# A change to a kernel

A Trainium2 kernel in raw Bass. Each change is traced through the code before it is run; then its result is given, and at the end why.

## The inputs

From the reference program:

~~~python
kernel_name = 'mk_adj_resnorm_d1_adj_r2_a04717'
_drawn_inputs = setup_inputs
def setup_inputs(seed: int=0):
    np.random.seed(seed)
    _w = jnp.asarray
    def _rec_inputs():
        import jax
        import jax.numpy as jnp
        _gk = jax.random.key(seed)
        x = -0.0005207 + 1.001 * jax.random.normal(jax.random.fold_in(_gk, 1), (8192, 128), jnp.float32)
        _w = (1.0 + jnp.arange(8192, dtype=jnp.float32)) ** (-0.5)
        _w = _w / _w.mean()
        _pij = jnp.clip(0.000244141 * _w[:, None] * _w[None, :], 0.0, 1.0)
        _a = jax.random.uniform(jax.random.fold_in(_gk, 2), (8192, 8192)) < _pij
        _a = jnp.logical_or(_a, jnp.eye(8192, dtype=bool))
        _af = _a.astype(jnp.float32)
        _af = _af * jax.random.uniform(jax.random.fold_in(_gk, 3), (8192, 8192), jnp.float32, 0.05, 1)
        adj = _af
        return (x, adj)
    x, adj = _rec_inputs()
    def _L0_gnn_setup():
        import jax, jax.numpy as jnp
        import numpy as np
        N, DIM = (8192, 128)
        def _gru_cell(x, h, W_ih, W_hh, b_ih, b_hh):
            gi = x @ W_ih.T + b_ih
            gh = h @ W_hh.T + b_hh
            i_r, i_z, i_n = jnp.split(gi, 3, axis=-1)
            h_r, h_z, h_n = jnp.split(gh, 3, axis=-1)
            r = jax.nn.sigmoid(i_r + h_r)
            z = jax.nn.sigmoid(i_z + h_z)
            n = jnp.tanh(i_n + r * h_n)
            return (1.0 - z) * n + z * h
        key = jax.random.key(seed)
        ks = jax.random.split(key, 8)
        states = jax.random.normal(ks[0], (N, DIM), dtype=jnp.float32)
        adj = jax.random.uniform(ks[1], (N, N), dtype=jnp.float32)
        s = 1.0 / np.sqrt(DIM)
        W_msg = jax.random.uniform(ks[2], (DIM, DIM), minval=-s, maxval=s, dtype=jnp.float32)
        b_msg = jax.random.uniform(ks[3], (DIM,), minval=-s, maxval=s, dtype=jnp.float32)
        W_ih = jax.random.uniform(ks[4], (3 * DIM, DIM), minval=-s, maxval=s, dtype=jnp.float32)
        W_hh = jax.random.uniform(ks[5], (3 * DIM, DIM), minval=-s, maxval=s, dtype=jnp.float32)
        b_ih = jax.random.uniform(ks[6], (3 * DIM,), minval=-s, maxval=s, dtype=jnp.float32)
        b_hh = jax.random.uniform(ks[7], (3 * DIM,), minval=-s, maxval=s, dtype=jnp.float32)
        return {'states': states, 'adj': adj, 'W_msg': W_msg, 'b_msg': b_msg, 'W_ih': W_ih, 'W_hh': W_hh, 'b_ih': b_ih, 'b_hh': b_hh}
    _L0_gnn_all = _L0_gnn_setup()
    _L0_gnn_in = {k: v for k, v in _L0_gnn_all.items() if k in ('W_msg', 'b_msg', 'W_ih', 'W_hh', 'b_ih', 'b_hh')}
    del _L0_gnn_all
    return {'x': x, 'adj': adj, 'L0_gnn_W_msg': _L0_gnn_in['W_msg'], 'L0_gnn_b_msg': _L0_gnn_in['b_msg'], 'L0_gnn_W_ih': _L0_gnn_in['W_ih'], 'L0_gnn_W_hh': _L0_gnn_in['W_hh'], 'L0_gnn_b_ih': _L0_gnn_in['b_ih'], 'L0_gnn_b_hh': _L0_gnn_in['b_hh']}
def setup_inputs(seed=0):
    import zlib
    import numpy as np
    out = dict(_drawn_inputs(seed))
    spreads = {}
    factors = {'L0_gnn_b_msg': 8.0, 'L0_gnn_b_ih': 3.106, 'L0_gnn_b_hh': 4.993}
    for name, (base, spread) in spreads.items():
        noise = np.random.default_rng([zlib.crc32(name.encode()), seed]).standard_normal(out[name].shape)
        drawn = base * np.exp(spread * noise) if base else spread * noise
        out[name] = jnp.asarray(drawn.astype(out[name].dtype))
    for name, factor in factors.items():
        out[name] = (out[name] * factor).astype(out[name].dtype)
    return out
~~~

## The kernel

This version passes the check below. Parts that the changes do not touch are left out, as marked.

~~~python
import concourse.bass as bass
from concourse import mybir
from contextlib import ExitStack
def gated_graph_layer(nc, x, adj, w_msg, b_msg, w_ih, w_hh, b_ih, b_hh, out):
    fp32 = mybir.dt.float32
    f32r = mybir.dt.float32r
    ALU = mybir.AluOpType
    ACT = mybir.ActivationFunctionType
    LANES = 32
    P = 128
    QUADS = P // LANES
    N, D = x.shape
    SPAN = N // QUADS
    BLOCKS = SPAN // LANES
    PER = 4
    SPLIT = PER - 1
    TILES = BLOCKS // PER
    ROWS = PER * P
    GROUPS = ROWS // LANES
    CHUNKS = 4
    QUARTERS = 4
    PIECES = BLOCKS // PER
    PIECES_CHUNK = PIECES // CHUNKS
    COLS = PIECES_CHUNK * PER * LANES
    RAW = 2
    RING = 4
# ... lines 27 to 33 stand in the diff
    WIDTH = ROWS // HALVES
    KEEP_MSG = 6
    KEEP_SUM = 8
    VE_QUADS = (0, 1)
    ACT_QUADS = (2, 3)
# ... lines 39 to 43 left out
    out_v = out.rearrange("(t p h) d -> t p h d", h=QUADS, t=TILES)
    def chunk_count(t, q):
        return CHUNK_INC * (CHUNKS // RAW * t + q // RAW + (1 if q % RAW else 0))
    def end_quad(h):
        return end_rows[h // 2][:, h * D:(h + 1) * D]
    def part(c):
# ... lines 50 to 59 stand in the diff
        return (SPLIT, SPLIT - 1, SPLIT, 2)[s % PER]
    def vector_blocks(s):
        return range(pool_blocks(s), split_blocks(s))
    def ve_lows(s):
        return sum(len(vector_blocks(k)) for k in range(s)) if s >= 0 else ve_lows(s + PIECES) - VE_TILE
    VE_TILE = sum(len(vector_blocks(k)) for k in range(PIECES))
    ctx = ExitStack()
    with ctx:
        def sb(name, shape, dt=fp32):
            return ctx.enter_context(nc.sbuf_tensor(name, shape, dt))
        def bank(name):
            return ctx.enter_context(nc.psum_tensor(name, [P, ROWS], fp32))
        def sem(name):
            return ctx.enter_context(nc.semaphore(name))
        raw = sb("raw", [P, RAW, GROUPS, COLS])
        turned = sb("turned", [P, RING, PER, ROWS])
        highs = [sb(f"high{k}", [P, split_blocks(PER - HALVES + k) * ROWS], f32r) for k in range(HALVES)]
        lows_of = [sb(f"low{k}", [P, split_blocks(PER - HALVES + k) * ROWS], f32r) for k in range(HALVES)]
        x_high = sb("x_high", [P, TILES, SPLIT * D], f32r)
        x_low = sb("x_low", [P, TILES, SPLIT * D], f32r)
        x_whole = sb("x_whole", [P, QUARTERS, SPLIT, D])
        x_high_last = sb("x_high_last", [P, QUARTERS, D], f32r)
# ... lines 82 to 88 stand in the diff
        state_high = sb("state_high", [P, ROWS], f32r)
        state_low = sb("state_low", [P, ROWS], f32r)
        msg_high, msg_low = state_high, state_low
        end_high, end_low = highs[0][:, 0:ROWS], lows_of[0][:, 0:ROWS]
        end_r, end_n, end_z = (turned[:, 0, k, :] for k in range(3))
# ... lines 94 to 96 left out
        rstd = sb("rstd", [P, QUADS])
        var_eps = sb("var_eps", [P, QUADS])
        four_eps = sb("four_eps", [P, QUADS])
        zero = sb("zero", [P, QUADS])
        waited = sb("waited", [P, 1])
# ... lines 102 to 116 stand in the diff
        ps_r = bank("ps_r")
# ... lines 118 to 136 stand in the diff
        high_copied = sem("high_copied")
        ve_low_done = sem("ve_low_done")
        high_used = sem("high_used")
        piece_used = sem("piece_used")
        ident_done = sem("ident_done")
        consts_done = sem("consts_done")
        w_turned = sem("w_turned")
        w_done = sem("w_done")
# ... lines 145 to 156 stand in the diff
        r_mm = sem("r_mm")
        z_mm = sem("z_mm")
        n_mm = sem("n_mm")
# ... lines 160 to 176 left out
        normed = sem("normed")
        normed_ve = sem("normed_ve")
        stored = sem("stored")
        block = ctx.enter_context(nc.Block())
        @block.sync
        def _(sp):
            def load_x(q):
                for h in SP_BANDS:
                    sp.dma_start(x_stage[LANES * h:LANES * (h + 1), x_blocks(q), :],
                                 x_v[h, :, x_blocks(q), :]).then_inc(x_in[q], 16)
            def load_half(k):
                cols = slice(k * HALF, (k + 1) * HALF)
# ... lines 189 to 199 stand in the diff
                    sp.dma_start(raw[LANES * h:LANES * (h + 1), slot, :, :],
                                 adj_v[h, t, :, :, q * COLS:(q + 1) * COLS]).then_inc(raw_in[slot], 16)
            def next_chunk(t, q):
                sp.wait_ge(piece_turned, PIECES * t + PIECES_CHUNK * (q - RAW + 1))
                load_chunk(t, q)
            def load_rows(t):
                if not isinstance(t, int) or t:
                    sp.wait_ge(state_turned, t)
                sp.dma_start(rows[:, :, :], rows_v[t]).then_inc(rows_in, 16)
# ... lines 209 to 232 stand in the diff
                next_chunk(1, q)
                if q == 0:
                    load_rows(1)
            with sp.Fori(2, TILES) as t:
                for q in range(CHUNKS):
                    if q == 2:
                        store(t - 2)
                    next_chunk(t, q)
# ... lines 241 to 265 stand in the diff
                    if k % (PIECES_CHUNK // HALVES) == 0:
# ... lines 267 to 274 stand in the diff
                    if vector_blocks(s - RING):
                        ve.wait_ge(ve_low_done, VE_TILE * t + ve_lows(s - RING + 1))
                src = raw[:, q % RAW, :, k * PER * LANES:(k + 1) * PER * LANES]
                dst = turned[:, s % RING, :, :].rearrange("p b (g c) -> p g b c", c=LANES)
                nc.vector.transpose(dst, src).then_inc(piece_turned, 1)
            def subtract_low(t, s, b, first):
                done = VE_TILE * t + ve_lows(s) + b - pool_blocks(s)
                ve.wait_ge(high_copied, done + 1)
                if not first or s >= HALVES:
                    ve.wait_ge(piece_used, PIECES * t + s - HALVES + 1)
                nc.vector.tensor_tensor(lows_of[s % HALVES][:, b * ROWS:(b + 1) * ROWS], turned[:, s % RING, b, :],
                                        ps_high[:, :], ALU.subtract).then_inc(ve_low_done, 1)
            def lows(t, s, first):
                for back in range(LAG, LAG + 2):
# ... lines 289 to 292 left out
                    for b in vector_blocks(piece):
                        if b - pool_blocks(piece) == back - LAG:
                            subtract_low(tile, piece, b, first and k >= 0)
            def early(t, s):
                if s == 15:
                    ve.wait_ge(state_high_done, t + 1)
# ... lines 299 to 305 stand in the diff
                if s == 9:
                    ve.wait_ge(r_done, u + 1)
                    if not isinstance(u, int) or u:
                        ve.wait_ge(stored, 16 * u)
                    nc.vector.scalar_tensor_tensor(mixed, ps_r[:, :], 1.0, half_hn,
                                                   ALU.add, ALU.mult).then_inc(gated, 1)
                if s == 10:
                    ve.wait_ge(gated, u + 1)
                    ve.wait_ge(n_mm, u + 1)
                    nc.vector.tensor_tensor(mixed, ps_n[:, :], mixed, ALU.add).then_inc(cand_in, 1)
                if s == 11:
                    ve.wait_ge(z_done, u + 1)
                    nc.vector.scalar_tensor_tensor(ps_h[:, :], tanh_z, 3.0, ps_h[:, :],
                                                   ALU.add, ALU.mult).then_inc(state_scaled, 1)
                    ve.wait_ge(cand_done, u + 1)
                    nc.vector.scalar_tensor_tensor(mixed, tanh_z, 1.0, ps_n[:, :],
                                                   ALU.subtract, ALU.mult).then_inc(cand_scaled, 1)
                    ve.wait_ge(state_scaled, u + 1)
                    ve.wait_ge(cand_scaled, u + 1)
                    nc.vector.tensor_tensor(mixed, ps_h[:, :], mixed, ALU.subtract).then_inc(total_done, 1)
                if s == 14:
                    ve.wait_ge(sum_turned, u + 1)
                    for h in range(QUADS):
                        nc.vector.bn_stats(stats[:, h, :], ps_m[:, h * D:(h + 1) * D]).then_inc(stats_done, 1)
                    ve.wait_ge(stats_done, QUADS * (u + 1))
                    nc.vector.tensor_copy(waited[:, :], zero[:, 0:1])
# ... lines 332 to 340 stand in the diff
                    ve.wait_ge(msg_high_done, TILES + c)
                    nc.vector.tensor_tensor(end_low[:, part(c)], agg[:, part(c)], end_high[:, part(c)].bitcast(fp32),
                                            ALU.subtract).then_inc(msg_done, 1)
                ve.wait_ge(stored, 16 * LAST)
                ve.wait_ge(hn_done, TILES)
                for c in range(HALVES):
                    ve.wait_ge(r_done, TILES + c)
                    nc.vector.scalar_tensor_tensor(mixed[:, part(c)], end_r[:, part(c)], 1.0, half_hn[:, part(c)],
                                                   ALU.add, ALU.mult).then_inc(gated, 1)
                for c in range(HALVES):
                    ve.wait_ge(n_mm, TILES)
                    ve.wait_ge(gated, TILES + c)
                    nc.vector.tensor_tensor(mixed[:, part(c)], ps_n[:, part(c)], mixed[:, part(c)],
                                            ALU.add).then_inc(cand_in, 1)
# ... lines 355 to 362 left out
                for c in range(HALVES):
                    ve.wait_ge(state_scaled, TILES + c)
                    ve.wait_ge(cand_scaled, TILES + c)
                    nc.vector.tensor_tensor(mixed[:, part(c)], ps_h[:, part(c)], mixed[:, part(c)],
                                            ALU.subtract).then_inc(total_done, 1)
# ... lines 368 to 371 left out
                ve.wait_ge(stats_done, QUADS * TILES)
                nc.vector.tensor_copy(waited[:, :], zero[:, 0:1])
                for h in range(QUADS):
                    nc.vector.bn_aggr(moments[:, h, :], stats[:, h, :]).then_inc(moments_done, 1)
                ve.wait_ge(moments_done, QUADS * TILES)
                ve.wait_ge(rstd_done, TILES)
                for h in VE_QUADS:
# ... lines 379 to 405 stand in the diff
                    turn(t, s, False)
                    lows(t, s, False)
                    gru(t - 1, s)
                    early(t, s)
            for s in range(PIECES - LAG, PIECES):
# ... lines 411 to 414 left out
        def _(act):
            def load_x(q):
                for h in ACT_BANDS:
                    act.dma_start(x_stage[LANES * h:LANES * (h + 1), x_blocks(q), :],
                                  x_v[h, :, x_blocks(q), :]).then_inc(x_in[q], 16)
            def load_half(k):
                cols = slice(k * HALF, (k + 1) * HALF)
# ... lines 422 to 432 stand in the diff
                    act.dma_start(raw[LANES * h:LANES * (h + 1), slot, :, :],
                                  adj_v[h, t, :, :, q * COLS:(q + 1) * COLS]).then_inc(raw_in[slot], 16)
            def next_chunk(t, s, last):
                q, k = divmod(s, PIECES_CHUNK)
                if k == PIECES_CHUNK - 1:
                    act.wait_ge(piece_turned, PIECES * t + s + 1)
# ... lines 439 to 442 left out
            def round_high(t, s, first):
                act.wait_ge(piece_turned, PIECES * t + s + 1)
                if not first or s >= HALVES:
                    act.wait_ge(high_used, PIECES * t + s - HALVES + 1)
# ... lines 447 to 453 left out
            def copy_high(t, s, b, first):
# ... lines 455 to 458 left out
                nc.scalar.activation(ps_high[:, :], highs[s % HALVES][:, b * ROWS:(b + 1) * ROWS].bitcast(fp32),
                                     ACT.Copy).then_inc(high_copied, 1)
            def copy_highs(t, s, first):
                for back in range(2):
# ... lines 463 to 466 left out
                    for b in vector_blocks(piece):
                        if b - pool_blocks(piece) == back:
                            copy_high(tile, piece, b, first and k >= 0)
            def early(t, s):
                if s == 13:
                    act.wait_ge(state_turned, t + 1)
# ... lines 473 to 488 stand in the diff
                    act.wait_ge(r_mm, u + 1)
                    nc.scalar.activation(ps_r[:, :], ps_r[:, :], ACT.Tanh, bias=half_bias[:, 0:1],
                                         scale=0.5).then_inc(r_done, 1)
                if s == 9:
                    act.wait_ge(z_mm, u + 1)
                    act.wait_ge(gated, u + 1)
                    nc.scalar.activation(tanh_z, ps_z[:, :], ACT.Tanh, bias=half_bias[:, 1:2],
                                         scale=0.5).then_inc(z_done, 1)
                    act.wait_ge(cand_in, u + 1)
                    nc.scalar.activation(ps_n[:, :], mixed, ACT.Tanh,
                                         bias=bias[:, B_IN:B_IN + 1]).then_inc(cand_done, 1)
                if s == 15:
                    act.wait_ge(shift_done, u + 1)
                    for h in range(QUADS):
# ... lines 503 to 518 stand in the diff
                    nc.scalar.activation(end_r[:, part(c)], ps_r[:, part(c)], ACT.Tanh, bias=half_bias[:, 0:1],
                                         scale=0.5).then_inc(r_done, 1)
                act.wait_ge(z_mm, TILES)
                for c in range(HALVES):
                    nc.scalar.activation(end_z[:, part(c)], ps_z[:, part(c)], ACT.Tanh, bias=half_bias[:, 1:2],
                                         scale=0.5).then_inc(z_done, 1)
                for c in range(HALVES):
                    act.wait_ge(cand_in, TILES + c)
                    nc.scalar.activation(end_n[:, part(c)], mixed[:, part(c)], ACT.Tanh,
                                         bias=bias[:, B_IN:B_IN + 1]).then_inc(cand_done, 1)
                act.wait_ge(shift_done, TILES)
# ... lines 530 to 565 stand in the diff
                    for s in range(PIECES):
                        next_chunk(t, s, False)
# ... lines 568 to 580 left out
        def _(pool):
            nc.gpsimd.memset(ident[:, :], 0.0).then_inc(ident_done, 1)
            pool.wait_ge(ident_done, 1)
            nc.gpsimd.affine_select(out=ident[:, :], in_=ident[:, :], compare_op=ALU.not_equal, fill=1.0, base=0,
                                    pattern=[[-1, P]], channel_multiplier=1).then_inc(ident_done, 1)
            def subtract_low(t, s, first):
                pool.wait_ge(high_done, PIECES * t + s + 1)
                if not first or s >= HALVES:
                    pool.wait_ge(piece_used, PIECES * t + s - HALVES + 1)
                n = pool_blocks(s) * ROWS
                nc.gpsimd.tensor_tensor(lows_of[s % HALVES][:, 0:n],
# ... lines 592 to 605 stand in the diff
                    nc.gpsimd.tensor_tensor(var_eps[:, :], moments[:, :, 1], four_eps[:, :],
                                            ALU.add).then_inc(var_done, 1)
                    nc.gpsimd.tensor_tensor(minus_mean[:, :], zero[:, :], moments[:, :, 0],
                                            ALU.subtract).then_inc(mean_done, 1)
# ... lines 610 to 614 left out
                    nc.gpsimd.tensor_tensor(shift[:, :], minus_mean[:, :], rstd[:, :],
                                            ALU.mult).then_inc(shift_done, 1)
            def last_norm():
                pool.wait_ge(moments_done, QUADS * TILES)
                nc.gpsimd.tensor_tensor(var_eps[:, :], moments[:, :, 1], four_eps[:, :],
                                        ALU.add).then_inc(var_done, 1)
# ... lines 621 to 623 left out
                nc.gpsimd.tensor_tensor(minus_mean[:, :], zero[:, :], moments[:, :, 0],
                                        ALU.subtract).then_inc(mean_done, 1)
                pool.wait_ge(rstd_done, TILES)
# ... lines 627 to 635 stand in the diff
            with pool.Fori(1, TILES) as t:
                for s in range(PIECES):
# ... lines 638 to 641 left out
        def _(pe):
            def x_block(blocks, last, s, b):
                return last[:, s // PER, :] if b == SPLIT else blocks[:, s, b * D:(b + 1) * D]
# ... lines 645 to 659 stand in the diff
                    nc.tensor.matmul(ps[:, :], x_whole[:, s // PER, s % PER, :], turned[:, s % RING, SPLIT, :],
                                     start=start, stop=False)
                pe.wait_ge(high_done, PIECES * t + s + 1)
                for b in range(split_blocks(s)):
                    rhs = highs[s % HALVES][:, b * ROWS:(b + 1) * ROWS]
                    nc.tensor.matmul(ps[:, :], x_block(x_low, x_low_last, s, b), rhs, start=False, stop=False)
                    last = nc.tensor.matmul(ps[:, :], x_block(x_high, x_high_last, s, b), rhs, start=False, stop=False)
                last.then_inc(high_used, 1)
            def low_products(t, s, odd):
                ps = sums[odd]
                stop = s == PIECES - 1
                n = split_blocks(s)
                pe.wait_ge(low_done, PIECES * t + s + 1)
                for b in range(n):
                    if b in vector_blocks(s):
                        pe.wait_ge(ve_low_done, VE_TILE * t + ve_lows(s) + b - pool_blocks(s) + 1)
                    last = nc.tensor.matmul(ps[:, :], x_block(x_high, x_high_last, s, b),
# ... lines 677 to 683 left out
            def early(t, s):
                if s == 10:
# ... lines 686 to 689 left out
                    for h in range(QUADS):
                        cols = ps_h[:, :].rearrange("d (p h) -> d h p", h=QUADS)[:, h, :]
                        last = nc.tensor.transpose(cols, rows[:, h, :], ident[:, :])
                    last.then_inc(state_turned, 1)
# ... lines 694 to 698 left out
                if s == 15:
                    if not isinstance(t, int) or t:
                        pe.wait_ge(z_done, t)
                    in_halves(ps_z, W_HZ, state_high, state_low, True, False)
            def gru(u, s):
                if s == 0:
# ... lines 705 to 715 stand in the diff
                if s == 6:
                    in_halves(ps_z, W_IZ, msg_high, msg_low, False, True).then_inc(z_mm, 1)
                    pe.wait_ge(hn_done, u + 1)
# ... lines 719 to 724 stand in the diff
                    last.then_inc(sum_turned, 1)
            def keep_busy(n):
# ... lines 727 to 737 stand in the diff
                keep_busy(KEEP_MSG)
                pe.wait_ge(msg_done, TILES + 1)
                in_halves(ps_r, W_IR, end_high, end_low, False, True).then_inc(r_mm, 1)
                in_halves(ps_z, W_IZ, end_high, end_low, False, True).then_inc(z_mm, 1)
                pe.wait_ge(hn_done, TILES)
                in_halves(ps_n, W_IN, end_high, end_low, True, True).then_inc(n_mm, 1)
                keep_busy(KEEP_SUM)
                pe.wait_ge(total_done, TILES + 1)
                for h in range(QUADS):
                    cols = mixed.rearrange("d (p h) -> d h p", h=QUADS)[:, h, :]
# ... lines 748 to 771 stand in the diff
                    products(t, s, odd, False)
                    low_products(t - 1, PIECES - 1, 1 - odd) if s == 0 else low_products(t, s - 1, odd)
# ... lines 774 to 797 left out
~~~

## The check

Each version is built for the chip and then run in the instruction-level simulator with its race detector on. The run must end, and the outputs must be finite and agree with the reference within bounds. A version can fail by a data race, a semaphore race, a deadlock, NaN or inf, wrong values, a read of memory that it has not written, or a refusal by the build. The simulator fills memory that was never written with NaN and refuses most reads of bytes that still belong to an earlier tile.

## Change 1, to the kernel above

~~~diff
--- before.py
+++ after.py
@@ -27,7 +27,7 @@
     HALVES = 2
     CHUNK_INC = 16 * QUADS
     HALF = COLS // 2
-    WARM_UP = 10
+    FOLD_BANKS = 3
     EPS = 1e-5
     LAG = 2
     LAST = TILES - 1
@@ -50,10 +50,6 @@
         return slice(c * WIDTH, (c + 1) * WIDTH)
     def x_blocks(q):
         return slice(q * BLOCKS // QUARTERS, (q + 1) * BLOCKS // QUARTERS)
-    def x_tiles(q):
-        return slice(q * TILES // QUARTERS, (q + 1) * TILES // QUARTERS)
-    def low_by_vector(q):
-        return q % 2 == 1
     def split_blocks(s):
         return PER if s % PER == PER - 1 else SPLIT
     def pool_blocks(s):
@@ -82,7 +78,6 @@
         x_low_last = sb("x_low_last", [P, QUARTERS, D], f32r)
         work = sb("work", [P, 3, ROWS])
         x_stage = raw[:, RAW // 2:, :, :].rearrange("p s g c -> p (s g c)").rearrange("p (b d) -> p b d", d=D)
-        x_split = x_stage.rearrange("p (t b) d -> p t (b d)", b=PER)
         agg, mixed, half_hn = (work[:, k, :] for k in range(3))
         tanh_z = half_hn
         y = mixed.rearrange("p (h d) -> p h d", d=D)
@@ -102,15 +97,15 @@
         minus_mean = sb("minus_mean", [P, QUADS])
         shift = sb("shift", [P, QUADS])
         minus_half = sb("minus_half", [P, QUADS])
-        staged = turned[:, RING - 1, :, :].rearrange("p b (k d) -> p (b k) d", d=D)
-        w_rows = staged[:, 0:7, :]
-        bias_rows = staged[0:7, 7, :]
+        w_rows = work.rearrange("p a (k d) -> p (a k) d", d=D)
+        bias_rows = w_rows[0:7, 7, :]
         w_msg_t = sb("w_msg_t", [P, D])
         w_high = sb("w_high", [P, 6, D], f32r)
         w_low = sb("w_low", [P, 6, D], f32r)
         ident = sb("ident", [P, P])
         bias = sb("bias", [P, 7])
-        half_bias = sb("half_bias", [P, 3])
+        half_each = sb("half_each", [P, 7])
+        half_bias = sb("half_bias", [P, 2])
         sums = (bank("ps_even"), bank("ps_odd"))
         ps_m = bank("ps_m")
         ps_h = bank("ps_h")
@@ -118,19 +113,23 @@
         ps_z = bank("ps_z")
         ps_n = bank("ps_n")
         ps_high = bank("ps_high")
-        end_msg = (ps_m, ps_high)
+        turned_banks = (ps_r, ps_z)
+        fold_banks = (ps_n, ps_high, ps_m)
         end_rows = (ps_m, ps_z)
-        W_IR, W_IZ, W_IN, W_HR, W_HZ, W_HN = range(6)
+        W_IR, W_IZ, W_IN, W_HR, W_HZ, W_HN, W_MSG = range(7)
         B_MSG, B_IR, B_IZ, B_IN, B_HR, B_HZ, B_HN = range(7)
         raw_in = [sem(f"raw_in{k}") for k in range(RAW)]
         x_in = [sem(f"x_in{k}") for k in range(QUARTERS)]
         w_in = sem("w_in")
-        x_whole_done = sem("x_whole_done")
+        w_msg_in = sem("w_msg_in")
+        w_msg_turned = sem("w_msg_turned")
+        w_msg_done = sem("w_msg_done")
+        x_turned = sem("x_turned")
+        xt_done = sem("xt_done")
+        x_folded = sem("x_folded")
         x_high_done = sem("x_high_done")
-        x_low_done_ve = sem("x_low_done_ve")
-        x_low_done_pool = sem("x_low_done_pool")
+        x_done = sem("x_done")
         half_in = [sem(f"half_in{k}") for k in range(HALVES)]
-        warmed = sem("warmed")
         piece_turned = sem("piece_turned")
         high_done = sem("high_done")
         low_done = sem("low_done")
@@ -145,12 +144,10 @@
         w_high_done = sem("w_high_done")
         w_low_done = sem("w_low_done")
         bias_done = sem("bias_done")
-        agg_done = sem("agg_done")
         rows_in = sem("rows_in")
         state_turned = sem("state_turned")
         state_high_done = sem("state_high_done")
         state_done = sem("state_done")
-        msg_mm = sem("msg_mm")
         relu_done = sem("relu_done")
         msg_high_done = sem("msg_high_done")
         msg_done = sem("msg_done")
@@ -189,11 +186,8 @@
                 for h in SP_BANDS:
                     sp.dma_start(raw[LANES * h:LANES * (h + 1), 0, :, cols],
                                  adj_v[h, 0, :, :, cols]).then_inc(half_in[k], 16)
-            def await_split():
-                sp.wait_ge(x_whole_done, QUARTERS)
-                sp.wait_ge(x_high_done, 2 * QUARTERS)
-                sp.wait_ge(x_low_done_ve, QUARTERS)
-                sp.wait_ge(x_low_done_pool, QUARTERS)
+            def await_turned():
+                sp.wait_ge(x_turned, PIECES)
             def load_chunk(t, q):
                 slot = q % RAW
                 for h in SP_BANDS:
@@ -209,24 +203,20 @@
             def store(u):
                 sp.wait_ge(normed, QUADS * (u + 1))
                 sp.dma_start(out_v[u], y).then_inc(stored, 16)
-            def store_quads():
-                for k in range(len(VE_QUADS)):
-                    sp.wait_ge(normed_ve, k + 1)
-                    sp.dma_start(out_v[LAST, :, VE_QUADS[k]], y[:, VE_QUADS[k], :]).then_inc(stored, 16)
-                    sp.wait_ge(normed, QUADS * LAST + k + 1)
-                    sp.dma_start(out_v[LAST, :, ACT_QUADS[k]], y[:, ACT_QUADS[k], :]).then_inc(stored, 16)
-            load_x(0)
-            load_x(1)
-            sp.dma_start(w_rows[:, 0, :], w_msg).then_inc(w_in, 16)
-            sp.dma_start(w_rows[:, 1:4, :], w_ih.rearrange("(k e) d -> e k d", e=P)).then_inc(w_in, 16)
-            sp.dma_start(bias_rows[1:4, :], b_ih.rearrange("(k e) -> k e", e=P)).then_inc(w_in, 16)
-            load_x(2)
-            load_x(3)
+            def store_pair():
+                sp.wait_ge(normed_ve, len(VE_QUADS))
+                sp.dma_start(out_v[LAST, :, VE_QUADS[0]:VE_QUADS[-1] + 1],
+                             y[:, VE_QUADS[0]:VE_QUADS[-1] + 1, :]).then_inc(stored, 16)
+            sp.dma_start(w_rows[:, W_MSG, :], w_msg).then_inc(w_msg_in, 16)
+            for q in range(QUARTERS):
+                load_x(q)
             load_half(0)
             load_half(1)
-            await_split()
+            await_turned()
             load_chunk(0, 1)
             load_rows(0)
+            sp.dma_start(w_rows[:, 0:3, :], w_ih.rearrange("(k e) d -> e k d", e=P)).then_inc(w_in, 16)
+            sp.dma_start(bias_rows[1:4, :], b_ih.rearrange("(k e) -> k e", e=P)).then_inc(w_in, 16)
             for q in range(RAW, CHUNKS):
                 next_chunk(0, q)
             for q in range(CHUNKS):
@@ -241,25 +231,20 @@
                     if q == 0:
                         load_rows(t)
             store(TILES - 2)
-            store_quads()
-            sp.wait_ge(stored, 16 * (TILES - 1 + QUADS))
+            store_pair()
+            sp.wait_ge(stored, 16 * (TILES - 1 + 2))
         @block.vector
         def _(ve):
-            def split_x(q):
-                ve.wait_ge(x_in[q], 16 * QUADS)
-                nc.vector.tensor_copy(x_high[:, x_tiles(q), :],
-                                      x_split[:, x_tiles(q), 0:SPLIT * D]).then_inc(x_high_done, 1)
-                last = (q + 1) * PER - 1
-                nc.vector.tensor_copy(x_high_last[:, q, :], x_split[:, last, SPLIT * D:]).then_inc(x_high_done, 1)
-                nc.vector.tensor_copy(x_whole[:, q, :, :],
-                                      x_split[:, last - SPLIT:last, SPLIT * D:]).then_inc(x_whole_done, 1)
-                if low_by_vector(q):
-                    ve.wait_ge(x_high_done, 2 * (q + 1))
-                    nc.vector.tensor_tensor(x_low_last[:, q, :], x_split[:, last, SPLIT * D:],
-                                            x_high_last[:, q, :].bitcast(fp32), ALU.subtract).then_inc(x_low_done_ve, 1)
-                    nc.vector.tensor_tensor(x_low[:, x_tiles(q), :], x_split[:, x_tiles(q), 0:SPLIT * D],
-                                            x_high[:, x_tiles(q), :].bitcast(fp32),
-                                            ALU.subtract).then_inc(x_low_done_ve, 1)
+            def split_low(s):
+                ps = fold_banks[s % FOLD_BANKS]
+                q, k = divmod(s, PER)
+                ve.wait_ge(x_high_done, s + 1)
+                nc.vector.tensor_tensor(x_low[:, s, :], ps[:, 0:SPLIT * D], x_high[:, s, :].bitcast(fp32), ALU.subtract)
+                if k == PER - 1:
+                    nc.vector.tensor_tensor(x_low_last[:, q, :], ps[:, SPLIT * D:], x_high_last[:, q, :].bitcast(fp32),
+                                            ALU.subtract).then_inc(x_done, 1)
+                else:
+                    nc.vector.tensor_copy(x_whole[:, q, k, :], ps[:, SPLIT * D:]).then_inc(x_done, 1)
             def turn(t, s, first):
                 q, k = divmod(s, PIECES_CHUNK)
                 if first and q == 0:
@@ -267,8 +252,8 @@
                         ve.wait_ge(half_in[k // (PIECES_CHUNK // HALVES)], CHUNK_INC)
                 elif k == 0:
                     ve.wait_ge(raw_in[q % RAW], chunk_count(t, q))
-                if first and s == RING - 1:
-                    ve.wait_ge(warmed, 1)
+                if first and s < RING:
+                    ve.wait_ge(x_folded, PER * (s + 1))
                 if not first or s >= RING:
                     ve.wait_ge(high_used, PIECES * t + s - RING + 1)
                     ve.wait_ge(low_done, PIECES * t + s - RING + 1)
@@ -299,7 +284,7 @@
                     nc.vector.tensor_tensor(state_low[:, :], ps_h[:, :], state_high[:, :].bitcast(fp32),
                                             ALU.subtract).then_inc(state_done, 1)
             def gru(u, s):
-                if s == 6:
+                if s == 5:
                     ve.wait_ge(msg_high_done, u + 1)
                     nc.vector.tensor_tensor(msg_low[:, :], ps_m[:, :], msg_high[:, :].bitcast(fp32),
                                             ALU.subtract).then_inc(msg_done, 1)
@@ -332,9 +317,9 @@
                     for h in range(QUADS):
                         nc.vector.bn_aggr(moments[:, h, :], stats[:, h, :]).then_inc(moments_done, 1)
             def last_gru():
-                for c in range(HALVES):
-                    ve.wait_ge(msg_mm, TILES + c)
-                    nc.vector.tensor_scalar(agg[:, part(c)], end_msg[c][:, part(c)], bias[:, B_MSG:B_MSG + 1], 0.0,
+                ve.wait_ge(piece_used, PIECES * TILES)
+                for c in range(HALVES):
+                    nc.vector.tensor_scalar(agg[:, part(c)], sums[1][:, part(c)], bias[:, B_MSG:B_MSG + 1], 0.0,
                                             ALU.add, ALU.max).then_inc(relu_done, 1)
                 for c in range(HALVES):
                     ve.wait_ge(relu_done, TILES + c)
@@ -379,27 +364,32 @@
                     nc.vector.tensor_scalar(y[:, h, :], end_quad(h), moments[:, h, 0:1], rstd[:, h:h + 1],
                                             ALU.subtract, ALU.mult).then_inc(normed_ve, 1)
             def prepare_weights():
+                ve.wait_ge(w_high_done, 2)
                 ve.wait_ge(w_done, 2)
-                nc.vector.tensor_tensor(half_bias[:, 0:2], bias[:, B_IR:B_IR + 2], bias[:, B_HR:B_HR + 2],
-                                        ALU.add).then_inc(bias_done, 1)
-                nc.vector.tensor_copy(half_bias[:, 2:3], bias[:, B_HN:B_HN + 1]).then_inc(bias_done, 1)
-                ve.wait_ge(w_high_done, 2)
-                nc.vector.tensor_tensor(w_low[:, 0:3, :], ps_h[:, D:4 * D].rearrange("p (k d) -> p k d", d=D),
+                nc.vector.tensor_tensor(w_low[:, 0:3, :], ps_h[:, 0:3 * D].rearrange("p (k d) -> p k d", d=D),
                                         w_high[:, 0:3, :].bitcast(fp32), ALU.subtract).then_inc(w_low_done, 1)
                 nc.vector.tensor_tensor(w_low[:, 3:6, :], ps_m[:, 0:3 * D].rearrange("p (k d) -> p k d", d=D),
                                         w_high[:, 3:6, :].bitcast(fp32), ALU.subtract).then_inc(w_low_done, 1)
-                ve.wait_ge(bias_done, 2)
-                nc.vector.tensor_scalar(half_bias[:, :], half_bias[:, :], 0.5, None,
-                                        ALU.mult).then_inc(bias_done, 1)
+                nc.vector.scalar_tensor_tensor(half_bias[:, :], ps_m[:, 3 * D + B_IR:3 * D + B_IR + 2], 0.5,
+                                               half_each[:, B_HR:B_HR + 2], ALU.mult, ALU.add).then_inc(bias_done, 1)
             nc.vector.memset(zero[:, :], 0.0).then_inc(consts_done, 1)
             nc.vector.memset(four_eps[:, :], 4 * EPS).then_inc(consts_done, 1)
             nc.vector.memset(minus_half[:, :], -0.5).then_inc(consts_done, 1)
-            for q in range(QUARTERS):
-                split_x(q)
-            prepare_weights()
+            for s in range(2 * PER):
+                split_low(s)
             for s in range(PIECES):
                 turn(0, s, True)
                 lows(0, s, True)
+                if s == 1:
+                    for k in range(8, 11):
+                        split_low(k)
+                if s == 2:
+                    for k in range(11, 15):
+                        split_low(k)
+                if s == 3:
+                    split_low(15)
+                if s == 10:
+                    prepare_weights()
                 early(0, s)
             with ve.Fori(1, TILES) as t:
                 for s in range(PIECES):
@@ -422,11 +412,28 @@
                 for h in ACT_BANDS:
                     act.dma_start(raw[LANES * h:LANES * (h + 1), 0, :, cols],
                                   adj_v[h, 0, :, :, cols]).then_inc(half_in[k], 16)
-            def await_split():
-                act.wait_ge(x_whole_done, QUARTERS)
-                act.wait_ge(x_high_done, 2 * QUARTERS)
-                act.wait_ge(x_low_done_ve, QUARTERS)
-                act.wait_ge(x_low_done_pool, QUARTERS)
+            def copy_turned(q):
+                for k in range(PER):
+                    s = q * PER + k
+                    act.wait_ge(x_turned, s + 1)
+                    nc.scalar.activation(turned[:, q, k, :], turned_banks[s % 2][:, :], ACT.Copy).then_inc(xt_done, 1)
+            def split_high(q):
+                for k in range(PER):
+                    s = q * PER + k
+                    ps = fold_banks[s % FOLD_BANKS]
+                    act.wait_ge(x_folded, s + 1)
+                    if k == PER - 1:
+                        nc.scalar.activation(x_high_last[:, q, :], ps[:, SPLIT * D:], ACT.Copy)
+                    nc.scalar.activation(x_high[:, s, :], ps[:, 0:SPLIT * D], ACT.Copy).then_inc(x_high_done, 1)
+            def prepare_weights():
+                act.wait_ge(w_turned, 1)
+                nc.scalar.activation(w_high[:, 0:3, :].rearrange("p k d -> p (k d)"), ps_h[:, 0:3 * D],
+                                     ACT.Copy).then_inc(w_high_done, 1)
+                nc.scalar.activation(w_high[:, 3:6, :].rearrange("p k d -> p (k d)"), ps_m[:, 0:3 * D],
+                                     ACT.Copy).then_inc(w_high_done, 1)
+                nc.scalar.activation(bias[:, :], ps_m[:, 3 * D:3 * D + 7], ACT.Copy).then_inc(w_done, 1)
+                nc.scalar.activation(half_each[:, :], ps_m[:, 3 * D:3 * D + 7], ACT.Copy,
+                                     scale=0.5).then_inc(w_done, 1)
             def load_chunk(t, q):
                 slot = q % RAW
                 for h in ACT_BANDS:
@@ -473,16 +480,17 @@
                     nc.scalar.activation(state_high[:, :], ps_h[:, :], ACT.Copy).then_inc(state_high_done, 1)
             def gru(u, s, odd):
                 if s == 2:
-                    copy_agg(u, odd)
+                    act.wait_ge(piece_used, PIECES * (u + 1))
+                    if not isinstance(u, int) or u:
+                        act.wait_ge(normed, QUADS * u)
+                    nc.scalar.activation(ps_m[:, :], sums[odd][:, :], ACT.Relu,
+                                         bias=bias[:, B_MSG:B_MSG + 1]).then_inc(relu_done, 1)
                     act.wait_ge(hn_mm, u + 1)
                     if not isinstance(u, int) or u:
                         act.wait_ge(cand_scaled, u)
-                    nc.scalar.activation(half_hn, ps_n[:, :], ACT.Identity, bias=half_bias[:, 2:3],
+                    nc.scalar.activation(half_hn, ps_n[:, :], ACT.Identity, bias=half_each[:, B_HN:B_HN + 1],
                                          scale=0.5).then_inc(hn_done, 1)
-                if s == 4:
-                    act.wait_ge(msg_mm, u + 1)
-                    nc.scalar.activation(ps_m[:, :], ps_m[:, :], ACT.Relu,
-                                         bias=bias[:, B_MSG:B_MSG + 1]).then_inc(relu_done, 1)
+                if s == 3:
                     act.wait_ge(relu_done, u + 1)
                     nc.scalar.activation(msg_high[:, :], ps_m[:, :], ACT.Copy).then_inc(msg_high_done, 1)
                 if s == 7:
@@ -503,16 +511,12 @@
                         nc.scalar.activation(y[:, h, :], ps_m[:, h * D:(h + 1) * D], ACT.Identity,
                                              bias=shift[:, h:h + 1], scale=rstd[:, h:h + 1]).then_inc(normed, 1)
             def last_gru():
-                act.wait_ge(piece_used, PIECES * TILES)
-                act.wait_ge(msg_mm, LAST)
-                for c in range(HALVES):
-                    nc.scalar.activation(agg[:, part(c)], sums[1][:, part(c)], ACT.Copy).then_inc(agg_done, 1)
                 for c in range(HALVES):
                     act.wait_ge(relu_done, TILES + c)
                     nc.scalar.activation(end_high[:, part(c)], agg[:, part(c)], ACT.Copy).then_inc(msg_high_done, 1)
                 act.wait_ge(hn_mm, TILES)
                 act.wait_ge(cand_scaled, LAST)
-                nc.scalar.activation(half_hn, ps_n[:, :], ACT.Identity, bias=half_bias[:, 2:3],
+                nc.scalar.activation(half_hn, ps_n[:, :], ACT.Identity, bias=half_each[:, B_HN:B_HN + 1],
                                      scale=0.5).then_inc(hn_done, 1)
                 act.wait_ge(r_mm, TILES)
                 for c in range(HALVES):
@@ -530,36 +534,43 @@
                 for h in ACT_QUADS:
                     nc.scalar.activation(y[:, h, :], end_quad(h), ACT.Identity,
                                          bias=shift[:, h:h + 1], scale=rstd[:, h:h + 1]).then_inc(normed, 1)
-            def copy_agg(u, odd):
-                act.wait_ge(piece_used, PIECES * (u + 1))
-                if not isinstance(u, int) or u:
-                    act.wait_ge(msg_mm, u)
-                nc.scalar.activation(agg, sums[odd][:, :], ACT.Copy).then_inc(agg_done, 1)
+                act.wait_ge(normed, QUADS * LAST + len(ACT_QUADS))
+                act.dma_start(out_v[LAST, :, ACT_QUADS[0]:ACT_QUADS[-1] + 1],
+                              y[:, ACT_QUADS[0]:ACT_QUADS[-1] + 1, :]).then_inc(stored, 16)
             load_x(0)
             load_x(1)
+            act.wait_ge(w_msg_turned, 1)
+            nc.scalar.activation(w_msg_t[:, :], sums[1][:, 0:D], ACT.Copy).then_inc(w_msg_done, 1)
+            act.wait_ge(x_in[0], 16 * QUADS)
+            load_x(2)
+            copy_turned(0)
+            act.wait_ge(x_in[1], 16 * QUADS)
+            load_x(3)
+            split_high(0)
+            copy_turned(1)
+            act.wait_ge(x_in[2], 16 * QUADS)
+            load_half(0)
+            copy_turned(2)
+            split_high(1)
+            act.wait_ge(x_in[3], 16 * QUADS)
+            load_half(1)
+            copy_turned(3)
+            load_chunk(0, 1)
             act.dma_start(bias_rows[0:1, :], b_msg.rearrange("(k e) -> k e", k=1)).then_inc(w_in, 16)
-            act.dma_start(w_rows[:, 4:7, :], w_hh.rearrange("(k e) d -> e k d", e=P)).then_inc(w_in, 16)
+            act.dma_start(w_rows[:, 3:6, :], w_hh.rearrange("(k e) d -> e k d", e=P)).then_inc(w_in, 16)
             act.dma_start(bias_rows[4:7, :], b_hh.rearrange("(k e) -> k e", e=P)).then_inc(w_in, 16)
-            load_x(2)
-            load_x(3)
-            load_half(0)
-            load_half(1)
-            act.wait_ge(w_turned, 1)
-            nc.scalar.activation(w_high[:, 0:3, :].rearrange("p k d -> p (k d)"), ps_h[:, D:4 * D],
-                                 ACT.Copy).then_inc(w_high_done, 1)
-            nc.scalar.activation(w_high[:, 3:6, :].rearrange("p k d -> p (k d)"), ps_m[:, 0:3 * D],
-                                 ACT.Copy).then_inc(w_high_done, 1)
-            nc.scalar.activation(w_msg_t[:, :], ps_h[:, 0:D], ACT.Copy).then_inc(w_done, 1)
-            nc.scalar.activation(bias[:, :], ps_m[:, 3 * D:3 * D + 7], ACT.Copy).then_inc(w_done, 1)
-            await_split()
-            load_chunk(0, 1)
+            split_high(2)
             for s in range(PIECES):
                 next_chunk(0, s, False)
                 round_high(0, s, True)
                 copy_highs(0, s, True)
                 early(0, s)
+                if s == 1:
+                    split_high(3)
+                if s == 6:
+                    prepare_weights()
                 if s == PIECES - 1:
-                    act.wait_ge(bias_done, 3)
+                    act.wait_ge(bias_done, 1)
             with act.Fori(1, TILES - 2, 2) as pair:
                 for odd in (1, 0):
                     t = pair + 1 - odd
@@ -592,14 +603,6 @@
                                         turned[:, s % RING, :, :].rearrange("p b r -> p (b r)")[:, 0:n],
                                         highs[s % HALVES][:, 0:n].bitcast(fp32),
                                         ALU.subtract).then_inc(low_done, 1)
-            def split_low(q):
-                last = (q + 1) * PER - 1
-                pool.wait_ge(x_high_done, 2 * (q + 1))
-                nc.gpsimd.tensor_tensor(x_low_last[:, q, :], x_split[:, last, SPLIT * D:],
-                                        x_high_last[:, q, :].bitcast(fp32), ALU.subtract).then_inc(x_low_done_pool, 1)
-                nc.gpsimd.tensor_tensor(x_low[:, x_tiles(q), :], x_split[:, x_tiles(q), 0:SPLIT * D],
-                                        x_high[:, x_tiles(q), :].bitcast(fp32),
-                                        ALU.subtract).then_inc(x_low_done_pool, 1)
             def gru(u, s):
                 if s == 13:
                     pool.wait_ge(moments_done, QUADS * (u + 1))
@@ -627,9 +630,6 @@
                 pool.wait_ge(mean_done, TILES)
                 nc.gpsimd.tensor_tensor(shift[:, :], minus_mean[:, :], rstd[:, :],
                                         ALU.mult).then_inc(shift_done, 1)
-            for q in range(QUARTERS):
-                if not low_by_vector(q):
-                    split_low(q)
             pool.wait_ge(consts_done, 3)
             for s in range(PIECES):
                 subtract_low(0, s, True)
@@ -645,15 +645,9 @@
             def products(t, s, odd, first):
                 ps = sums[odd]
                 if s == 0 and not first:
-                    pe.wait_ge(agg_done, t - 1)
-                if first and s % QUARTERS == 0:
-                    q = s // QUARTERS
-                    pe.wait_ge(x_whole_done, q + 1)
-                    pe.wait_ge(x_high_done, 2 * (q + 1))
-                    if low_by_vector(q):
-                        pe.wait_ge(x_low_done_ve, 2 * (q // 2 + 1))
-                    else:
-                        pe.wait_ge(x_low_done_pool, 2 * (q // 2 + 1))
+                    pe.wait_ge(relu_done, t - 1)
+                if first:
+                    pe.wait_ge(x_done, s + 1)
                 start = s == 0
                 if split_blocks(s) == SPLIT:
                     pe.wait_ge(piece_turned, PIECES * t + s + 1)
@@ -705,11 +699,6 @@
                     if not isinstance(u, int) or u:
                         pe.wait_ge(cand_scaled, u)
                     in_halves(ps_n, W_HN, state_high, state_low, True, True).then_inc(hn_mm, 1)
-                if s == 2:
-                    pe.wait_ge(agg_done, u + 1)
-                    if not isinstance(u, int) or u:
-                        pe.wait_ge(normed, QUADS * u)
-                    nc.tensor.matmul(ps_m[:, :], w_msg_t[:, :], agg, start=True, stop=True).then_inc(msg_mm, 1)
                 if s == 5:
                     pe.wait_ge(msg_done, u + 1)
                     in_halves(ps_r, W_IR, msg_high, msg_low, False, True).then_inc(r_mm, 1)
@@ -719,6 +708,7 @@
                     in_halves(ps_n, W_IN, msg_high, msg_low, True, True).then_inc(n_mm, 1)
                 if s == 11:
                     pe.wait_ge(total_done, u + 1)
+                    pe.wait_ge(msg_done, u + 1)
                     for h in range(QUADS):
                         cols = mixed.rearrange("d (p h) -> d h p", h=QUADS)[:, h, :]
                         last = nc.tensor.transpose(ps_m[:, h * P:(h + 1) * P], cols, ident[:, :])
@@ -727,11 +717,6 @@
                 for _k in range(n):
                     nc.tensor.matmul(ps_high[:, :], w_high[:, W_HN, :], state_high[:, :], start=True, stop=True)
             def last_gru():
-                pe.wait_ge(normed, QUADS * LAST)
-                for c in range(HALVES):
-                    pe.wait_ge(agg_done, TILES + c)
-                    nc.tensor.matmul(end_msg[c][:, part(c)], w_msg_t[:, :], agg[:, part(c)],
-                                     start=True, stop=True).then_inc(msg_mm, 1)
                 pe.wait_ge(cand_scaled, LAST)
                 in_halves(ps_n, W_HN, state_high, state_low, True, True).then_inc(hn_mm, 1)
                 pe.wait_ge(relu_done, TILES + 1)
@@ -748,24 +733,54 @@
                     last = nc.tensor.transpose(end_quad(h), cols, ident[:, :])
                     if h % 2 == 1:
                         last.then_inc(sum_turned, 1)
+            def turn_x(q):
+                pe.wait_ge(x_in[q], 16 * QUADS)
+                for k in range(PER):
+                    s = q * PER + k
+                    if s >= 2:
+                        pe.wait_ge(xt_done, s - 1)
+                    for b in range(PER):
+                        last = nc.tensor.transpose(turned_banks[s % 2][:, b * P:(b + 1) * P], x_stage[:, s * PER + b, :],
+                                                   ident[:, :])
+                    last.then_inc(x_turned, 1)
+            def fold_x(q):
+                for k in range(PER):
+                    s = q * PER + k
+                    pe.wait_ge(xt_done, s + 1)
+                    if s >= FOLD_BANKS:
+                        pe.wait_ge(x_done, s - FOLD_BANKS + 1)
+                    for b in range(PER):
+                        last = nc.tensor.matmul(fold_banks[s % FOLD_BANKS][:, b * D:(b + 1) * D],
+                                                turned[:, q, k, b * P:(b + 1) * P], w_msg_t[:, :], start=True, stop=True)
+                    last.then_inc(x_folded, 1)
+            def turn_weights():
+                pe.wait_ge(w_in, 16 * 5)
+                pe.wait_ge(x_done, PIECES)
+                for k in range(6):
+                    dst = ps_h[:, k * D:(k + 1) * D] if k < 3 else ps_m[:, (k - 3) * D:(k - 2) * D]
+                    nc.tensor.transpose(dst, w_rows[:, k, :], ident[:, :])
+                nc.tensor.transpose(ps_m[:, 3 * D:3 * D + 7], bias_rows, ident[0:7, 0:7]).then_inc(w_turned, 1)
             pe.wait_ge(ident_done, 2)
-            pe.wait_ge(w_in, 16 * 6)
-            for k in range(7):
-                dst = ps_h[:, k * D:(k + 1) * D] if k < 4 else ps_m[:, (k - 4) * D:(k - 3) * D]
-                last = nc.tensor.transpose(dst, w_rows[:, k, :], ident[:, :])
-            nc.tensor.transpose(ps_m[:, 3 * D:3 * D + 7], bias_rows, ident[0:7, 0:7]).then_inc(w_turned, 1)
-            for _k in range(WARM_UP):
-                last = nc.tensor.matmul(ps_z[:, :], ident[:, :],
-                                        w_rows[:, 0:PER, :].rearrange("p k d -> p (k d)"), start=True, stop=True)
-            last.then_inc(warmed, 1)
+            pe.wait_ge(w_msg_in, 16)
+            nc.tensor.transpose(sums[1][:, 0:D], w_rows[:, W_MSG, :], ident[:, :]).then_inc(w_msg_turned, 1)
+            pe.wait_ge(w_msg_done, 1)
+            turn_x(0)
+            fold_x(0)
+            turn_x(1)
+            turn_x(2)
+            fold_x(1)
+            turn_x(3)
+            fold_x(2)
+            fold_x(3)
             for s in range(PIECES):
                 products(0, s, 0, True)
                 if s:
                     low_products(0, s - 1, 0)
-                if s == 8:
-                    pe.wait_ge(w_done, 2)
-                    pe.wait_ge(w_high_done, 2)
+                if s == 5:
+                    turn_weights()
+                if s == 10:
                     pe.wait_ge(w_low_done, 2)
+                    pe.wait_ge(bias_done, 1)
                 early(0, s)
             def tile(t, odd):
                 for s in range(PIECES):
~~~

### Trace

1. The diff, in order.
- Constants: `WARM_UP` goes, `FOLD_BANKS = 3` arrives; `x_tiles`, `low_by_vector` and `x_split` go.
- `w_rows` and `bias_rows` move from `turned` slot 3 to `work`; `half_each` [P,7] is new, `half_bias` shrinks to 2 columns.
- Banks: `turned_banks = (ps_r, ps_z)`, `fold_banks = (ps_n, ps_high, ps_m)`; `end_msg` goes.
- Semaphores: the `x_*`, `w_msg_*` and `xt_done` chain replaces `x_whole_done`, the two `x_low_done`, `warmed`, `agg_done`, `msg_mm`.
- Sync: `await_turned`, weight loads after `load_rows(0)`, `store_pair`.
- Vector: `split_low`, the `x_folded` wait in `turn`, message low at s=5, Relu in `last_gru` straight from `sums[1]`, `prepare_weights` at s=10.
- Scalar: `copy_turned`, `split_high`, `prepare_weights`, fused Relu at s=2, a final store.
- GpSimd: x split removed.
- Tensor: `turn_x`, `fold_x`, `turn_weights`; message matmuls removed.

2. Sizes. TILES=16 follows from N=8192 and ROWS=512; BLOCKS=64, PIECES=16, COLS=512. One `raw` slot holds 16*512=8192 floats, so `x_stage` is slot 1, 64 blocks of 128. `work` gives 12 rows of 128: weights 0 to 5, `W_MSG` 6, biases 7. Two sync loads and three scalar loads raise `w_in`, meeting `16 * 5`.

3. Can `load_chunk(0, 1)` overwrite `x_stage` too early? Sync waits `x_turned` 16; scalar has passed `copy_turned(3)`, whose last wait is `act.wait_ge(x_turned, s + 1)` with s=15. The increment sits on the last transpose of each s, and the Trainium skill's TensorE page has matmuls complete in program order. Safe.

4. Does `turn(0, s)` overwrite transposed x still needed? `ve.wait_ge(x_folded, PER * (s + 1))` gives 4, 8, 12, 16 for slots 0 to 3, which is exactly when `fold_x(s)` is finished. Closed.

5. Does the prologue deadlock? Tensor, fold s=3, needs `x_done` 1: scalar reaches `split_high(0)` after `copy_turned(0)`, and vector does `split_low(0)`. `turn_x(1)` at s=6 needs `xt_done` 5, from `copy_turned(1)` after `split_high(0)`. Fold s=7 needs `x_done` 5, from `split_high(1)`. Fold s=11 needs `x_done` 9, which is `split_low(8)`, run by vector at loop s=1, after `turn(0,1)` whose wait is `x_folded` 8. Fold s=15 needs `x_done` 13, `split_low(12)`, at vector s=2; it needs `x_high_done` 13 from scalar `split_high(3)` at scalar s=1, which needs only `piece_turned` 2. `turn(0,2)` needs `x_folded` 12. No cycle.

6. Are the fold banks free of other users while folding? `ps_n` and `ps_m` have no other writer until `turn_weights`, which waits `x_done` 16, and the gates of later tiles. `ps_high` has one: `copy_high` writes it by `nc.scalar.activation(ps_high[:, :], ...)`. The folds with s%3==1 land in `ps_high`: 1, 4, 7, 10, 13.

7. When is the first `copy_high`? `pool_blocks` is (3,2,3,2) and `split_blocks` is (3,3,3,4), so `vector_blocks(1)` is {2} and `vector_blocks(3)` is {2,3}. Piece 1, block 2 has `b - pool_blocks(piece)` = 0, hence `back` 0. The line forming the piece from s and `back` is left out; with `back` 0 the natural reading is scalar s=1, after `round_high(0,1)`. `copy_highs` stands before `if s == 1: split_high(3)`.

8. What orders it against fold 10 and fold 13? Scalar arrives there after `split_high(2)`, which proves `x_folded` 12 and through it `x_done` 9. `round_high` 0 and 1 add only `piece_turned` 1 and 2, since s < HALVES. Vector's `split_low(10)`, which reads `ps_high`, is the `x_done` 11 event, unproven for scalar. Tensor's fold 13 waits `x_done` 11, then writes `ps_high`; nothing makes it wait for `high_copied`, nor the copy for it.

9. Could the omitted waits of `copy_high` close this? They are unchanged code, so they cannot name the new `x_done`, `x_folded` or `x_high_done`. A wait on `ve_low_done` for the first block has target 0. A wait that `split_low(13)` has finished would have to come through vector's later work; at s=1 that lies behind `split_high(3)`, which scalar has not yet issued, so such a wait would hang instead.

10. The values. If fold 13 is written first, `copy_high` destroys it before `split_high(3)` reads it, and `x_high[:, 13]` holds adjacency values. If the copy is first, fold 13 destroys it before `subtract_low(0, 1, 2)` reads at vector s=3. Neither order is right, as both results must live in one bank. Were the copy at s=2 instead, scalar would have proved `x_folded` 16, hence `x_done` 13; vector's `split_low(13)` read, the `x_done` 14 event, would still be unordered with the copy. Either reading leaves a bank used by two engines with no wait, which the PSUM page calls a hardware collision if the two accesses come at the same time.

11. Remaining places. `x_done` rides the last of two or three vector operations; the Trainium skill says that queue is strict FIFO, and scalar's `x_high_last` precedes the signalled copy likewise. `turn_weights` at s=5 precedes scalar's `prepare_weights` at s=6 and vector's at s=10; tensor waits `w_low_done` 2 only at its own s=10: no cycle. `relu_done` t-1 frees `sums[odd]` of tile t-2. Relu at s=2 waits `normed` for `ps_m`. Final `stored` is 16*(15+2): fifteen stores, sync's pair, scalar's pair. These hold. Folding the message weight into x is algebraically the same product.

12. Weighing. The fault is the shared `ps_high`: the first `copy_high` against `split_low(10)` and fold 13, unordered among scalar, vector and tensor. Wrong values would follow, but the race detector meets the unordered accesses first. The remaining doubt is the omitted piece index in `copy_highs`. The forecast is a data race.

Verdict before the run: it fails with a data race (chance of passing: 14 in 100).

### Result

The version failed with a data race.

~~~text
PsumBankConflict: PSUM bank conflict (core 0): Activation WRITE(ps_high) and the earlier PE WRITE(ps_high) both use PSUM bank 7, partitions 0-31, and nothing orders them: the earlier instruction is PE instruction #121 and engine Activation is only synchronized with PE instructions through #113.
Prior Instruction I-1792 :  PE Matmult out=[dt.float32@ps_high_set+384:[[512, 128], [1, 128]]] in=[dt.float32@w_msg_t_set:[[128, 128], [1, 128]], dt.float32@turned_set+7040:[[8192, 128], [1, 128]]] start_tensor_calc=True stop_tensor_calc=True tile_size=(128, 128) tile_position=(0, 0)  update:S[x_folded]++1
Current Instruction I-678 : ACT Activation wait:S[high_done]>=2 out=[dt.float32@ps_high_set:[[512, 128], [1, 512]]] in=[dt.float32@high1_set+1024:[[2048, 128], [1, 512]], 0, 1, 0] func=ActivationFunctionType.Copy  update:S[high_copied]++1
~~~

## Trying a fix

Step 8 found this fault: PE #121 is the last matmul of fold 13, Activation is synchronized through #113, fold 11, and I-678 is the first `copy_high`. The repair needs a fold bank without such a user; `ps_h` stays idle until `turn_weights`, behind `x_done` 16.

~~~diff
--- before.py
+++ after.py
@@ -115,5 +115,5 @@
         ps_high = bank("ps_high")
         turned_banks = (ps_r, ps_z)
-        fold_banks = (ps_n, ps_high, ps_m)
+        fold_banks = (ps_n, ps_h, ps_m)
         end_rows = (ps_m, ps_z)
         W_IR, W_IZ, W_IN, W_HR, W_HZ, W_HN, W_MSG = range(7)
~~~

The folds no longer touch `ps_high`, so `copy_high` has it alone until `keep_busy`. The first later writer of `ps_h` is `turn_weights`, which waits `x_done` 16 and so follows the reads of both `split_high` and `split_low`. The rotation stays at three and no bank is added, so the waits that step 5 traced are unchanged. A second fault hidden behind this one, in the moved weight load or the final store, is the remaining risk; a pass is likely. Chance of passing: 84 in 100.

The patched version passed the check.

The run confirms that moving the folds off `ps_high` removes the conflict and that no second fault lay behind it for this check; the patched version was not run on a chip. The patch cures the fault: one bank name changes, the rotation stays at three, and no wait or overlap is given up. "has it alone" holds for writers only, since vector's `subtract_low` reads `ps_high`.

## Why change 1 failed

The deciding rule, from the message, is that two engines touching one bank and quadrant need an order. In the original, no fold existed; besides `copy_high`, the printed writers of `ps_high` were the ending's `end_msg` and `keep_busy`.

On a chip. The values would likely be wrong too. If fold 13 comes first, the copy destroys it before `split_high(3)` reads it. If the copy comes first, fold 13, which must precede `split_low(13)` at vector s=2, likely destroys the copy before its subtraction at s=3 (the piece line is left out). Overlap is the PSUM page's collision. Not run.

The trace in hindsight. The forecast was right. Step 8 decided it: fold 13 is unordered with the copy, the very pair reported. Step 5 says `split_high(3)` "needs only `piece_turned` 2"; its first trip also waits `x_folded` 13. Step 11's "two or three vector operations" is two on both branches of `split_low`. Steps 7 and 9 leaned on left-out lines of `copy_highs` and `copy_high`; the message settles piece 1, block 2. Step 9 also calls `x_high_done` new; the original already had it, so its age alone could not rule it out of the left-out waits. Step 8's other pair, `split_low(10)`, is not in the message. Step 11 rests unsignalled writes on queue order; the patched version keeps them and passes, which settles nothing about a chip.

To carry over. When a prologue borrows a PSUM bank in rotation, list every main-loop instruction that reads or writes that bank. Check that each engine's first such access is ordered, directly or through another engine's wait, after the last borrowed trip's write and after every read of it.
